# A change to a kernel

A Trainium2 kernel in raw Bass. Each change is traced through the code before it is run; then its result is given, and at the end why.

## The inputs

From the reference program:

~~~python
kernel_name = 'mk_lm_tower_d1_tok_ids256_r4_29c906'
~~~

The reference program's inputs, by name, type and shape:

~~~text
x: int32 [8, 512]
L0_tok_token_emb: float32 [8000, 64]
L0_tok_instr_emb: float32 [1024, 64]
L0_tok_arg_emb: float32 [1024, 64]
L0_tok_gamma: float32 [64]
L0_tok_beta: float32 [64]
L0_attn_Wcq: float32 [64, 96]
L0_attn_q_norm_w: float32 [96]
L0_attn_Wq_nope: float32 [96, 512]
L0_attn_Wq_rope: float32 [96, 1024]
L0_attn_Wckv: float32 [64, 32]
L0_attn_kv_norm_w: float32 [32]
L0_attn_Wk_nope: float32 [32, 512]
L0_attn_Wv: float32 [32, 512]
L0_attn_Wk_rope: float32 [64, 64]
L0_attn_W_imp: float32 [64, 1]
L0_attn_Wsel_k: float32 [64, 1536]
L0_attn_Wsel_v: float32 [64, 512]
L0_attn_Wwin_k: float32 [64, 1536]
L0_attn_Wwin_v: float32 [64, 512]
L0_attn_Wgate: float32 [64, 3]
L0_attn_Wproj: float32 [512, 64]
L0_ffn_router_w: float32 [8, 64]
L0_ffn_w1: float32 [8, 64, 64]
L0_ffn_b1: float32 [8, 64]
L0_ffn_w2: float32 [8, 64, 64]
L0_ffn_b2: float32 [8, 64]
~~~

## The kernel

This version passes the check below. Parts that the changes do not touch are left out, as marked.

~~~python
import concourse.bass as bass
from concourse import mybir
from contextlib import ExitStack
B, T, C = 8, 512, 64
P = 128
NT = T // P
TILES = B * NT
NH, NOPE, ROPE, VD = 16, 32, 64, 32
HD = NOPE + ROPE
CQ, CKV = 96, 32
KEEP = 128
QW = NOPE + ROPE + NOPE
LAT = CQ + CKV + ROPE
# ... lines 14 to 18 left out
PSCALE = 2.0 ** 15
K_ID, K_MASK, K_COS, K_SIN, K_IOTA, K_DESC, K_STK, K_END = 0, 128, 384, 704, 1024, 1152, 1164, 1228
# ... lines 21 to 25 left out
def tower(nc, d, out):
    fp32, bf16, fp16, i32 = mybir.dt.float32, mybir.dt.bfloat16, mybir.dt.float16, mybir.dt.int32
    ALU, ACT, AX = mybir.AluOpType, mybir.ActivationFunctionType, mybir.AxisListType
    ds = bass.ds
    ctx = ExitStack()
    with ctx:
        def sb(name, shape, dt=fp32):
            return ctx.enter_context(nc.sbuf_tensor(name, shape, dt))
# ... lines 34 to 38 left out
        ident = cst[:, K_ID:K_ID + P]
        cos5 = cst[:, K_COS:K_COS + 5 * ROPE].rearrange("p (t r) -> p t r", t=5)
        sin5 = cst[:, K_SIN:K_SIN + 5 * ROPE].rearrange("p (t r) -> p t r", t=5)
# ... lines 42 to 80 left out
        xn_all = sb("xn_all", [P, TILES * C])
        xnT_all = sb("xnT_all", [P, B * T])
# ... lines 83 to 95 left out
        vall = sb("vall", [P, 9, NH * VD])
# ... lines 97 to 109 left out
        xn_b = sb("xn_b", [P, NT, C])
        xnT_b = sb("xnT_b", [P, T])
# ... lines 112 to 115 left out
        k1T = sb("k1T", [P, 2, T], fp16)
# ... lines 117 to 119 left out
        qs = [sb(f"qs{i}", [P, NT, QW]) for i in range(2)]
        kk = [sb(f"kk{i}", [P, 5, P]) for i in range(2)]
        work = big[:].rearrange("p a n -> p (a n)")
        NPR, NRT, NOB = 7 * P, 2 * 5 * ROPE, NT * 3 * VD
        pr = [work[:, i * NPR:(i + 1) * NPR] for i in range(2)]
        pT = [work[:, (2 + i) * NPR:(3 + i) * NPR].bitcast(fp16).rearrange("p (c n) -> p c n", c=2) for i in range(2)]
        rt = [work[:, 4 * NPR + i * NRT:4 * NPR + (i + 1) * NRT].rearrange("p (a t r) -> p a t r", a=2, t=5)
# ... lines 127 to 136 stand in the diff
        qkinv = sb("qkinv", [P, 3])
        kfix = sb("kfix", [P, 1])
        unscale = sb("unscale", [P, 1])
# ... lines 140 to 149 left out
        S = [ps(f"S{i}", [P, 1024]) for i in range(2)]
        PT = ps("PT", [P, 1024])
        O = ps("O", [P, 512])
        X = ps("X", [P, 512])
        s = {n: sem(n) for n in [
            "ld_x", "ld_cst", "ld_w", "ld_wimp", "gathered0", "gathered1", "gathered2", "kconst",
            "dve_chain", "pool_chain", "act_chain", "pe_chain",
# ... lines 157 to 168 stand in the diff
            "ffn_h", "ffn_gelu", "ffn_cb", "ffn_hs", "ffn_y", "ffn_yT", "ffn_back", "ffn_out1", "ffn_out", "stored"]}
# ... lines 170 to 176 left out
                self.eng.wait_ge(self.sem, self.n)
# ... lines 178 to 187 stand in the diff
            return b * NX + len(LEAD)
# ... lines 189 to 191 left out
        def _(sp):
# ... lines 193 to 211 left out
            for dst, name in ((wkw_raw, "L0_attn_Wwin_k"), (wks_raw, "L0_attn_Wsel_k")):
                src = d[name].rearrange("c (h r) -> c h r", h=NH)
# ... lines 214 to 236 left out
            def load_ranks(b):
                sp.dma_start(rank_b[:], rankT[:, ds(b, 1), :].rearrange("p a t -> p (a t)")).then_inc(s["ld_rank"], 16)
            def load_rows(b):
                sp.dma_start(xnT_b[0:C], xnT_all[0:C, ds(b * T, T)]).then_inc(s["ld_xnT"], 16)
            load_latents(0)
# ... lines 242 to 259 stand in the diff
                sp.dma_start(out_v[ds(b, 1)].rearrange("a p t c -> (a p) t c"),
                             h_all[:, ds(b * NT * C, NT * C)].rearrange("p (t c) -> p t c", t=NT)).then_inc(s["stored"], 16)
            sp.wait_ge(s["stored"], 16 * B)
        @block.gpsimd
        def _(g):
            ch = Chain(g, "pool_chain")
            g.memset(ones[:], 1.0).then_inc(s["kconst"], 1)
# ... lines 267 to 273 stand in the diff
                g.memset(vh[i][:, 1, :, VD:VD + 1], 0.0).then_inc(s["ones_col"], 1)
            g.sem_inc(s["osum_done"], 2)
            g.memset(b2[:], 0.0).then_inc(s["kconst"], 1)
            g.memset(pairsel_in[:], 0.0).then_inc(s["kconst"], 1)
            g.sem_inc(s["xn_row"], 1)
            g.sem_inc(s["xn_kept"], 16)
            g.sem_inc(s["t2_up"], 32)
            g.wait_ge(s["idx_ready"], 1)
            tables = [d["L0_tok_token_emb"], d["L0_tok_instr_emb"], d["L0_tok_arg_emb"]]
            for b in range(B):
                for t in range(NT):
                    for a in range(3):
# ... lines 286 to 289 left out
                        ).then_inc(s[f"gathered{[b_lo <= b < b_hi for b_lo, b_hi in PARTS].index(True)}"], 16)
# ... lines 291 to 297 stand in the diff
                    g.tensor_tensor(krc[i], kr[:, half * hb + i], cos5[:, 0:NT, :], ALU.mult)
                    last = g.tensor_tensor(krs[i], kr[:, half * hb + i], sin5[:, 0:NT, :], ALU.mult)
# ... lines 300 to 305 left out
            g.wait_ge(s["lat_rsqrt"], 1)
# ... lines 307 to 357 stand in the diff
                g.nop(nofuse=True)
                h3 = h_all[:, ds(i * (NT * C), NT * C)].rearrange("p (t c) -> p t c", t=NT)
                g.tensor_scalar(lnr[:], lnmv[:, :, 1], 1e-5, None, ALU.add).then_inc(s["ln_pool"], 1)
# ... lines 361 to 364 left out
                g.tensor_tensor(x3, x3, lnr[:].unsqueeze(2).to_broadcast([P, NT, C]), ALU.mult).then_inc(s["xn_row"], 1)
# ... lines 366 to 383 left out
                last.then_inc(s["comb_ready"], 1)
# ... lines 385 to 409 stand in the diff
            ch.link(g.tensor_tensor(b2_rest[:], b2[:], b2_parts[:, 0, 0:C], ALU.subtract))
            ch.link(g.tensor_copy(b2_parts[:, 1, 0:C], b2_rest[:]))
            g.tensor_tensor(b2_parts[:, 2, 0:C], b2_rest[:], b2_parts[:, 1, 0:C], ALU.subtract)
            g.memset(lat_f[:, 1024:1024 + 3 * T], 0.0)
# ... lines 414 to 420 stand in the diff
            normalise(B - 1, xn_all[:, (B - 1) * NT * C:].rearrange("p (t c) -> p t c", t=NT))
            weight_parts(B - 1, B, 2)
        @block.scalar
        def _(act):
            def copy(dst, src):
                return nc.scalar.activation(dst, src, ACT.Copy)
            act.sem_inc(s["x_evac"], 1)
            act.sem_inc(s["probs_ready"], 2)
            k = 0
            for b_lo, b_hi in PARTS:
# ... lines 431 to 438 left out
                for b in range(b_lo, b_hi):
                    for k2 in range(2):
                        act.wait_ge(s["lat_psum"], 2 * b + k2 + 1)
                        src = [S[1], PT][b % 2][:, 512 * k2:512 * k2 + 2 * (LAT + 3)].rearrange("p (t c) -> p t c", t=2)
# ... lines 443 to 454 left out
            nc.scalar.activation(gate_all[:], gate_all[:], ACT.Exp).then_inc(s["gexp_out"], 1)
# ... lines 456 to 467 stand in the diff
                act.wait_ge(s["max_ready"], U + 1)
                act.wait_ge(s["pT_psum"], U + 1)
                for k, (lo, n) in enumerate(((0, n1), (4 * P, n2), (5 * P, n3))):
# ... lines 471 to 485 stand in the diff
                    if rows is not None and t == 2:
                        i = 2 if lo == 0 else 3
                        last = copy(xnT_b[0:C, i * P:(i + 1) * P], PT[0:C, 3 * P:4 * P] if lo == 0 else ZT[0:C])
# ... lines 489 to 509 stand in the diff
                        value(b + 1, (t - 2) * 2)
                    if last < 2 or t < 1:
                        probs(u + 3, (t + 3) % NT, b, U + t + 3)
                    if last == 1 and nxt is None and t == 1:
                        route_exp(0, B - 1, 1)
# ... lines 515 to 518 left out
            def value(b, i):
                act.wait_ge(s["v_psum"], b * 9 + i + 1)
                if i < 4:
# ... lines 522 to 532 stand in the diff
                    evac(k1n[:], X[:, 0:T], x)
# ... lines 534 to 553 stand in the diff
                if not first:
                    attended(2)
# ... lines 556 to 574 stand in the diff
                last_heads(b, nxt)
# ... lines 576 to 613 left out
        def _(dve):
# ... lines 615 to 667 left out
            v.tensor_copy(wrow[:, 8:9], wrow[:, 3:4]).then_inc(s["wrow_ready"], 1)
# ... lines 669 to 679 stand in the diff
            for raw, buf in ((wvw_raw, wvwh), (wvs_raw, wvsh)):
# ... lines 681 to 683 left out
            v.scalar_tensor_tensor(wvh[0:CKV, 1], wv[0:CKV], vscale[0:CKV, 1:2], wvh[0:CKV, 0], ALU.mult, ALU.subtract).then_inc(s["wv_scaled"], 1)
# ... lines 685 to 688 left out
                v.tensor_copy(buf[C:P, 1], buf[0:C, 1]).then_inc(s["wv_scaled"], 1)
# ... lines 690 to 699 left out
                v.tensor_copy(buf[C:P, 1], buf[0:C, 1]).then_inc(s["wqk_split"], 1)
# ... lines 701 to 723 left out
            for i, (b_lo, b_hi) in enumerate(PARTS):
                n0, n1 = b_lo * NT, b_hi * NT
# ... lines 726 to 754 left out
                v.scalar_tensor_tensor(cqT[0:CQ, 1, :], X[0:CQ, 0:T], 1.0, cqT[0:CQ, 0, :], ALU.mult, ALU.subtract).then_inc(s["x_low"], 1)
            def split_rows(b):
                dve.wait_ge(s["ld_xnT"], b * 16 + 16)
                v.tensor_copy(xh[0:C], xnT_b[0:C]).then_inc(s["x_rows"], 1)
                dve.wait_ge(s["x_rows"], b * 2 + 1)
                v.tensor_tensor(xh[C:P], xnT_b[0:C], xh[0:C], ALU.subtract).then_inc(s["x_rows"], 1)
            def split_selected(b, x):
                dve.wait_ge(s["x_evac"], x + 2)
                v.tensor_copy(selh[0:C], selxT[0:C]).then_inc(s["x_sel"], 1)
                dve.wait_ge(s["x_sel"], b * 2 + 1)
                v.tensor_tensor(selh[C:P], selxT[0:C], selh[0:C], ALU.subtract).then_inc(s["x_sel"], 1)
# ... lines 766 to 786 left out
            v.tensor_copy(rankT[:], S[0][:, 0:NT * B].rearrange("p (t b) -> p b t", t=NT)).then_inc(s["phaseA"], 1)
# ... lines 788 to 799 stand in the diff
                par = u % 2
                n1, n2, n3 = kblocks(t)
# ... lines 802 to 818 left out
            def value(b, i):
                dve.wait_ge(s["v_psum"], b * 9 + i + 1)
                if i < 4:
                    v.tensor_scalar(vall[:, i, :], VBANK[i % 4], qkinv[:, 2:3], None, ALU.mult).then_inc(s["v_dve"], 1)
                else:
                    v.tensor_copy(vall[:, i, :], VBANK[i % 4]).then_inc(s["v_dve"], 1)
# ... lines 825 to 834 left out
            def choose(b_lo, b_hi, step, k):
                n0, n1 = b_lo * NT, b_hi * NT
# ... lines 837 to 870 left out
            def split_keys(b, x):
# ... lines 872 to 874 left out
                v.scalar_tensor_tensor(k1T[:, 1, :], k1n[:], qkscale[:, 2:3], k1T[:, 0, :], ALU.mult, ALU.subtract).then_inc(s["k1_moved"], 1)
            def turn(b, H, p, last, nxt=None, rows=None):
# ... lines 877 to 890 stand in the diff
                    if last < 2 or t < 3:
                        take_lo(u + 1, (t + 1) % NT, U + t + 1)
                    if rows is not None and t == 1:
                        row_stats(rows)
                    if nxt is None and last == 1:
                        choose(0, B - 1, t, 1)
                    if nxt is None and last == 2 and t < 2:
                        choose(0, B - 1, t + 4, 1)
                    if nxt is not None and last == 2 and t >= 2:
                        if t == 2:
                            dve.wait_ge(s["v_split"], H + 1)
                        value(b + 1, (t - 2) * 2 + 1)
                combine(p, b, H)
# ... lines 904 to 982 left out
# ... lines 983 to 988 stand in the diff
            for a, src in enumerate((xf, instr, argsf)):
# ... lines 990 to 1040 left out
            def x_wait(x):
                pe.wait_ge(s["x_evac"], x + 1)
            def q_proj(h, x):
                x_wait(x)
                pe.nop(nofuse=True)
                for t in range(NT):
                    for c, a in ((0, 0), (0, 1), (1, 0)):
                        last = mm(X[:, t * QW:(t + 1) * QW], cqT[:, c, t * P:(t + 1) * P],
                                  wqh[:, a].rearrange("c h q -> c (h q)")[:, ds(h * QW, QW)], start=(c + a == 0), stop=(c == 1))
                last.then_inc(s["x_ready"], 1)
            def k_proj(h, x):
# ... lines 1052 to 1057 left out
                for a in range(2):
# ... lines 1059 to 1080 stand in the diff
                    x_wait(x)
                    pe.wait_ge(s["ld_lat"], b * 32 + 32)
                    for t in range(NT):
                        last = tp(X[0:CQ, t * P:(t + 1) * P], lat_b[:, t, 0:CQ], ident)
# ... lines 1085 to 1091 stand in the diff
                elif kind == "sel":
                    x_wait(x)
                    pe.wait_ge(s["onehot_ready"], b + 1)
                    for t in range(NT):
# ... lines 1096 to 1101 stand in the diff
                    pe.wait_ge(s["x_rows"], b * 2 + 2)
                    pe.wait_ge(s["x_sel"], b * 2 + 2)
                    k_proj(int(kind[2]), x)
            def scores(u, t, par, U):
# ... lines 1106 to 1119 stand in the diff
                src = pr[u % 2]
                if rows is not None and t == 1:
                    pe.wait_ge(s["xn_row"], rows + 2)
                    pe.nop(nofuse=True)
                    turn_rows(0, 2)
                    turn_rows(1, 3)
                if rows is not None and t in (0, 2):
                    pe.nop(nofuse=True)
                if rows is not None and t == 2:
                    turn_rows(2, 3)
                    turn_rows(3, 7)
                if rows is not None and t == 0:
# ... lines 1132 to 1139 stand in the diff
            def values(u, t, p, U, first):
                pe.wait_ge(s["pT_sb"], U + 2)
# ... lines 1142 to 1153 left out
                last.then_inc(s["pv_done"], 1)
            def turn(h, H, xb, p, last, b=None, nxt=None, rows=None):
# ... lines 1156 to 1180 stand in the diff
                        value(b, (t - 2) * 2)
                        value(b, (t - 2) * 2 + 1)
                    values(u, t, p, U + t, H)
            def value(b, i):
                if i >= 4 and i % 2 == 0:
                    pe.wait_ge(s["v_act"], b * 5 + (i - 4) // 2 + 1)
                if i >= 4 and i % 2 == 1:
                    pe.wait_ge(s["v_dve"], b * 4 + (i - 5) // 2 + 1)
                if i == 0:
                    pe.wait_ge(s["k1_moved"], b * 2 + 2)
                if i < 4:
                    for c, a in ((0, 0), (0, 1), (1, 0)):
                        last = mm(VBANK[i % 4], k1T[:, c, i * P:(i + 1) * P], wvh[:, a], start=(c + a == 0), stop=(c == 1))
                elif i < 8:
                    for a in range(2):
                        last = mm(VBANK[i % 4], xh[:, (i - 4) * P:(i - 3) * P], wvwh[:, a], start=(a == 0), stop=(a == 1))
                else:
                    for a in range(2):
                        last = mm(VBANK[i % 4], selh[:], wvsh[:, a], start=(a == 0), stop=(a == 1))
                last.then_inc(s["v_psum"], 1)
            def behind(b, nxt, H, first):
                def attended(c):
                    if c >= 2:
                        pe.wait_ge(s[["oT_act", "oT_dve"][c % 2]], (b - 1) * 2 + 1)
# ... lines 1205 to 1219 stand in the diff
                    attended(0)
# ... lines 1221 to 1228 stand in the diff
                    attended(3)
# ... lines 1230 to 1241 left out
                last.then_inc(s["attn_psum"], 1)
# ... lines 1243 to 1249 stand in the diff
                    pe.wait_ge(s["t2_up"], 32 * (b + 2))
                for c in chunks:
# ... lines 1252 to 1254 left out
                    half = slice((c % 2) * C, (c % 2) * C + C)
                    mm(S[c // 2][:, (c % 2) * 512:(c % 2) * 512 + 512], w1[half, c // 2].rearrange("i e o -> i (e o)"),
                       xnT_all[half, b * T:(b + 1) * T], start=True, stop=True).then_inc(s["ffn_h"], 1)
# ... lines 1258 to 1270 stand in the diff
# ... lines 1271 to 1273 left out
            with pe.Fori(0, B - 1) as b:
# ... lines 1275 to 1286 stand in the diff
            def turn_weights(k, rows):
# ... lines 1288 to 1419 left out
~~~

## The check

Each version is built for the chip and then run in the instruction-level simulator with its race detector on. The run must end, and the outputs must be finite and agree with the reference within bounds. A version can fail by a data race, a semaphore race, a deadlock, NaN or inf, wrong values, a read of memory that it has not written, or a refusal by the build. The simulator fills memory that was never written with NaN and refuses most reads of bytes that still belong to an earlier tile.

## Change 1, to the kernel above

~~~diff
--- before.py
+++ after.py
@@ -127,10 +127,10 @@
               for i in range(2)]
         obr = [work[:, 4 * NPR + 2 * NRT + i * NOB:4 * NPR + 2 * NRT + (i + 1) * NOB].rearrange("p (t k d) -> p t k d", t=NT, k=3)
                for i in range(2)]
-        qT = [sb(f"qT{i}", [P, T]) for i in range(2)]
+        qparts = sb("qparts", [P, 2, NT, QW], fp16)
+        kparts = sb("kparts", [P, 2, 5, P], fp16)
         qh = [sb(f"qh{i}", [P, 2, T], fp16) for i in range(2)]
-        kwT = [sb(f"kwT{i}", [P, T]) for i in range(2)]
-        ksT = [sb(f"ksT{i}", [P, KEEP]) for i in range(2)]
+        kh = [sb(f"kh{i}", [P, 2, 5 * P], fp16) for i in range(2)]
         vh = [sb(f"vh{i}", [P, 2, 9, VD + 1], fp16) for i in range(2)]
         wrow = sb("wrow", [P, 11])
         vscale = sb("vscale", [P, 2])
@@ -157,12 +157,12 @@
             "pos_ready", "posT", "idx_ready", "emb_summed", "var_ready", "std_ready", "xn_ready",
             "xnT_psum", "xnT_sb", "lat_psum", "lat_sb", "lat_rsqrt", "lat_done", "imp_sb", "imp_psum", "rank_ready", "rank_psum", "rank_sb",
             "gsum_psum", "gexp_in", "gexp_out", "wq_scaled", "wT_psum", "wT_sb", "wabs_psum", "wabs_sb",
-            "phaseA", "zero_rows", "wrow_ready", "wbound_psum", "wv_scaled", "wqk_split", "q_high", "q_split", "x_low", "x_rows", "x_sel", "ones_col",
+            "phaseA", "zero_rows", "wrow_ready", "wbound_psum", "wv_scaled", "wqk_split", "q_high", "q_split", "k_high", "k_split", "q_turned", "k_turned", "x_low", "x_rows", "x_sel", "ones_col",
             "ld_lat", "ld_rank", "ld_xnT", "onehot_ready", "k1_moved",
             "v_psum", "v_act", "v_dve", "v_high", "v_split",
             "scores_ready", "max_ready", "probs_ready", "pT_psum", "pT_hi", "pT_sb", "pv_done", "comb_done",
             "coef_chain", "osum_part", "osum_done",
-            "x_ready", "x_evac", "rope_tmp", "rope_q", "rope_k",
+            "x_ready", "x_evac", "rope_tq", "rope_tk", "rope_q", "rope_k",
             "oT_psum", "oT_act", "oT_dve", "attn_psum", "h_done",
             "ld_ffn", "ln_chain", "ln_stats", "ln_pool", "xn_row", "t2_psum", "t2_sb", "t2_up", "xn_kept", "rl_psum", "rl_sb",
             "rexp_in", "rexp_out", "comb", "part_chain", "comb_ready", "pairsel_ready", "cT_psum", "cT_sb",
@@ -178,10 +178,10 @@
         VBANK = [S[0][:, 0:512], S[0][:, 512:1024], S[1][:, 0:512], S[1][:, 512:1024]]
         ZT = PT[:, 7 * P:8 * P]
         TBANK = [X[0:C, :], S[0][0:C, 0:512]]
-        LEAD = ["cq", "k1", "qp0", "qp1", "sel", "kp0", "kp1", "qT0", "kT0", "sT0", "qT1"]
-        NX = (NH - 2) * 4 + 1 + len(LEAD)
+        LEAD = ["cq", "qp0", "sel", "k1", "kp0", "qp1", "kp1"]
+        NX = (NH - 2) * 2 + len(LEAD)
         def x_index(p, kind):
-            return 4 * p + ["kT", "qp", "kp", "qT"].index(kind)
+            return 2 * p + ["kp", "qp"].index(kind)
         def x_lead(kind):
             return LEAD.index(kind) - len(LEAD)
         def xbase(b):
@@ -242,18 +242,45 @@
             load_rows(0)
             sp.wait_ge(s["phaseA"], 1)
             load_ranks(0)
+            def turn_keys(par, H):
+                sp.wait_ge(s["k_split"], H + 1)
+                sp.nop(nofuse=True)
+                sp.wait_ge(s["scores_ready"], H * NT + NT)
+                sp.nop(nofuse=True)
+                sp.dma_start_transpose(out=kh[par][:].rearrange("p a (t n) -> p (a t) n", n=P),
+                                       in_=kparts[:].rearrange("p a t n -> p (a t n)")).then_inc(s["k_turned"], 16)
+            def turn_queries(par, H):
+                sp.wait_ge(s["q_split"], H + 1)
+                sp.nop(nofuse=True)
+                sp.wait_ge(s["scores_ready"], H * NT + NT)
+                sp.nop(nofuse=True)
+                sp.dma_start_transpose(out=qh[par][:].rearrange("p a (t n) -> p (a t) n", n=P),
+                                       in_=qparts[:].rearrange("p a t n -> p (a t n)")).then_inc(s["q_turned"], 16)
+            def turn_first(b):
+                turn_queries(0, b * NH)
+                turn_keys(0, b * NH)
+                turn_queries(1, b * NH + 1)
+                turn_keys(1, b * NH + 1)
             with sp.Fori(0, B - 1) as b:
-                sp.wait_ge(s["x_ready"], xbase(b) + x_lead("sel") + 1)
+                turn_first(b)
                 load_latents(b + 1)
                 load_ranks(b + 1)
-                sp.wait_ge(s["x_ready"], xbase(b) + x_index(NH - 3, "kp") + 1)
                 load_rows(b + 1)
-            for b in range(B - 1):
-                sp.wait_ge(s["xn_row"], b + 2)
-                sp.dma_start(xn_all[:, b * NT * C:(b + 1) * NT * C].rearrange("p (t c) -> p t c", t=NT), xn_b[:]).then_inc(s["xn_kept"], 16)
-                sp.wait_ge(s["rl_psum"], b + 1)
+                with sp.Fori(0, NH // 2 - 1) as hp:
+                    for par in range(2):
+                        turn_keys(par, b * NH + hp * 2 + (par + 2))
+                        turn_queries(par, b * NH + hp * 2 + (par + 2))
+            turn_first(B - 1)
+            for hp in range(NH // 2 - 1):
+                turn_keys(0, (B - 1) * NH + hp * 2 + 2)
+                turn_queries(0, (B - 1) * NH + hp * 2 + 2)
+                sp.wait_ge(s["xn_row"], hp + 2)
+                sp.dma_start(xn_all[:, hp * NT * C:(hp + 1) * NT * C].rearrange("p (t c) -> p t c", t=NT), xn_b[:]).then_inc(s["xn_kept"], 16)
+                turn_keys(1, (B - 1) * NH + hp * 2 + 3)
+                turn_queries(1, (B - 1) * NH + hp * 2 + 3)
+                sp.wait_ge(s["rl_psum"], hp + 1)
                 for half in range(2):
-                    sp.dma_start(xnT_all[half * C:half * C + C, b * T:(b + 1) * T], xnT_b[0:C]).then_inc(s["t2_up"], 16)
+                    sp.dma_start(xnT_all[half * C:half * C + C, hp * T:(hp + 1) * T], xnT_b[0:C]).then_inc(s["t2_up"], 16)
             out_v = out.rearrange("b (t p) c -> b p t c", p=P)
             with sp.Fori(0, B) as b:
                 sp.wait_ge(s["ffn_out"], b + 1)
@@ -267,7 +294,9 @@
             g.memset(wknBD[:], 0.0).then_inc(s["kconst"], 1)
             g.memset(wimp[:], 0.0).then_inc(s["kconst"], 1)
             for i in range(2):
-                g.memset(kk[i][:, :, 0:NOPE], 0.0).then_inc(s["kconst"], 1)
+                g.memset(kparts[:, i, :, 0:NOPE], 0.0).then_inc(s["kconst"], 1)
+            g.sem_inc(s["q_turned"], 16)
+            g.sem_inc(s["k_turned"], 16)
             g.memset(lat_all[:, :, LAT:LATP], 0.0).then_inc(s["kconst"], 1)
             for i in range(2):
                 g.memset(vh[i][:, 0, :, VD:VD + 1], 1.0).then_inc(s["ones_col"], 1)
@@ -291,7 +320,8 @@
             kr = lat_all[:, :, CQ + CKV:LAT].rearrange("p (b t) r -> p b t r", b=B)
             hf, hb = ROPE // 2, B // 2
             krc, krs = ([buf[i // 2].rearrange("p (b t r) -> p b t r", b=2, t=NT)[:, i % 2] for i in range(hb)]
-                        for buf in ([q[:].rearrange("p t q -> p (t q)") for q in qs], [q[:] for q in qT]))
+                        for buf in ([q[:].rearrange("p t q -> p (t q)") for q in qs],
+                                    [q[:].rearrange("p a n -> p (a n)").bitcast(fp32) for q in qh]))
             for half in range(2):
                 g.wait_ge(s["lat_sb"], B * (half + 1))
                 for i in range(hb):
@@ -307,51 +337,61 @@
             for lo, hi, f in ((0, CQ, st[:, 2, 0:TILES]), (CQ, P, st[:, 2, TILES:])):
                 g.tensor_tensor(lat_all[:, :, lo:hi], lat_all[:, :, lo:hi],
                                 f.unsqueeze(2).to_broadcast([P, TILES, hi - lo]), ALU.mult).then_inc(s["lat_done"], 1)
-            def rope(src, tmp, done, tiles, base_tmp):
+            def rope(src, tmp, part, done, tiles, n):
                 v = src[:, 0:tiles, NOPE:HD]
                 g.tensor_tensor(tmp[:, 0, 0:tiles, :], v, cos5[:, 0:tiles, :], ALU.mult)
-                g.tensor_tensor(tmp[:, 1, 0:tiles, :], v, sin5[:, 0:tiles, :], ALU.mult).then_inc(s["rope_tmp"], 1)
-                g.wait_ge(s["rope_tmp"], base_tmp)
+                g.tensor_tensor(tmp[:, 1, 0:tiles, :], v, sin5[:, 0:tiles, :], ALU.mult).then_inc(part, 1)
+                g.wait_ge(part, n)
                 hf = ROPE // 2
                 g.tensor_tensor(src[:, 0:tiles, NOPE:NOPE + hf], tmp[:, 0, 0:tiles, 0:hf], tmp[:, 1, 0:tiles, hf:ROPE], ALU.subtract)
                 g.tensor_tensor(src[:, 0:tiles, NOPE + hf:HD], tmp[:, 0, 0:tiles, hf:ROPE], tmp[:, 1, 0:tiles, 0:hf], ALU.add).then_inc(done, 1)
             def rope_q(par, b, hh, x):
                 g.wait_ge(s["x_evac"], x + 2)
-                rope(qs[par], rt[0], s["rope_q"], NT, b * (2 * NH) + hh * 2 + 1)
+                rope(qs[par], rt[0], s["rope_tq"], s["rope_q"], NT, b * NH + hh + 1)
             def rope_k(par, b, hh, x):
                 g.wait_ge(s["x_evac"], x + 2)
-                rope(kk[par], rt[1], s["rope_k"], 5, b * (2 * NH) + hh * 2 + 2)
-            def split_query(par, b, hh, x):
-                g.wait_ge(s["x_evac"], x + 2)
+                rope(kk[par], rt[1], s["rope_tk"], s["rope_k"], 5, b * NH + hh + 1)
+            def split_query(par, b, hh):
+                H = b * NH + hh
+                g.wait_ge(s["rope_q"], H + 1)
                 g.nop(nofuse=True)
-                g.tensor_copy(qh[par][:, 0, :], qT[par][:]).then_inc(s["q_high"], 1)
-                g.wait_ge(s["q_high"], b * NH + hh + 1)
+                g.wait_ge(s["q_turned"], H * 16 + 16)
                 g.nop(nofuse=True)
-                g.tensor_tensor(qh[par][:, 1, :], qT[par][:], qh[par][:, 0, :], ALU.subtract).then_inc(s["q_split"], 1)
+                g.tensor_copy(qparts[:, 0], qs[par][:]).then_inc(s["q_high"], 1)
+                g.wait_ge(s["q_high"], H + 1)
+                g.nop(nofuse=True)
+                g.tensor_tensor(qparts[:, 1], qs[par][:], qparts[:, 0], ALU.subtract).then_inc(s["q_split"], 1)
+            def split_key(par, b, hh):
+                H = b * NH + hh
+                g.wait_ge(s["rope_k"], H + 1)
+                g.nop(nofuse=True)
+                g.wait_ge(s["k_turned"], H * 16 + 16)
+                g.nop(nofuse=True)
+                g.tensor_copy(kparts[:, 0, :, NOPE:P], kk[par][:, :, NOPE:P]).then_inc(s["k_high"], 1)
+                g.wait_ge(s["k_high"], H + 1)
+                g.nop(nofuse=True)
+                g.tensor_tensor(kparts[:, 1, :, NOPE:P], kk[par][:, :, NOPE:P], kparts[:, 0, :, NOPE:P], ALU.subtract).then_inc(s["k_split"], 1)
+            def query(par, b, hh, x):
+                rope_q(par, b, hh, x)
+                split_query(par, b, hh)
+            def key(par, b, hh, x):
+                rope_k(par, b, hh, x)
+                split_key(par, b, hh)
             def branch_sum(par, b, hh):
                 g.wait_ge(s["comb_done"], b * NH + hh + 2)
                 g.wait_ge(s["osum_done"], b * NH + hh + 2)
                 g.tensor_tensor(osum[:], obr[par][:, :, 0, :], obr[par][:, :, 1, :], ALU.add).then_inc(s["osum_part"], 1)
                 g.wait_ge(s["osum_part"], b * NH + hh + 1)
                 g.tensor_tensor(o_b[:, :, ds(hh * VD, VD)], osum[:], obr[par][:, :, 2, :], ALU.add).then_inc(s["osum_done"], 1)
-            def split_values(par, b, hh):
-                V = vall[:, :, ds(hh * VD, VD)]
-                g.tensor_copy(vh[par][:, 0, :, 0:VD], V).then_inc(s["v_high"], 1)
+            def low_values(par, b, hh):
                 g.wait_ge(s["v_high"], b * NH + hh + 1)
                 g.nop(nofuse=True)
-                g.tensor_tensor(vh[par][:, 1, :, 0:VD], V, vh[par][:, 0, :, 0:VD], ALU.subtract).then_inc(s["v_split"], 1)
-            def split_first(b):
-                g.wait_ge(s["v_act"], b * 5 + 5)
-                g.wait_ge(s["v_dve"], b * 4 + 4)
-                g.nop(nofuse=True)
-                split_values(0, b, 0)
-            rope_q(0, 0, 0, xbase(0) + x_lead("qp0"))
-            rope_k(0, 0, 0, xbase(0) + x_lead("kp0"))
-            rope_q(1, 0, 1, xbase(0) + x_lead("qp1"))
-            rope_k(1, 0, 1, xbase(0) + x_lead("kp1"))
-            split_query(0, 0, 0, xbase(0) + x_lead("qT0"))
-            split_first(0)
-            split_query(1, 0, 1, xbase(0) + x_lead("qT1"))
+                g.tensor_tensor(vh[par][:, 1, :, 0:VD], vall[:, :, ds(hh * VD, VD)], vh[par][:, 0, :, 0:VD], ALU.subtract).then_inc(s["v_split"], 1)
+            query(0, 0, 0, xbase(0) + x_lead("qp0"))
+            key(0, 0, 0, xbase(0) + x_lead("kp0"))
+            query(1, 0, 1, xbase(0) + x_lead("qp1"))
+            low_values(0, 0, 0)
+            key(1, 0, 1, xbase(0) + x_lead("kp1"))
             def normalise(i, x3):
                 g.wait_ge(s["ln_stats"], i + 1)
                 g.wait_ge(s["xn_kept"], i * 16 + 16)
@@ -385,25 +425,22 @@
             def heads(b, rows=False):
                 with g.Fori(0, NH // 2 - 1) as hp:
                     for par in range(2):
-                        split_values(1 - par, b, hp * 2 + (par + 1))
-                        rope_q(par, b, hp * 2 + (par + 2), xbase(b) + hp * 8 + x_index(par, "qp"))
-                        rope_k(par, b, hp * 2 + (par + 2), xbase(b) + hp * 8 + x_index(par, "kp"))
+                        key(par, b, hp * 2 + (par + 2), xbase(b) + hp * 4 + x_index(par, "kp"))
+                        query(par, b, hp * 2 + (par + 2), xbase(b) + hp * 4 + x_index(par, "qp"))
                         if rows and par == 0:
                             normalise(hp, xn_b[:])
-                        split_query(par, b, hp * 2 + (par + 2), xbase(b) + hp * 8 + x_index(par, "qT"))
+                        low_values(1 - par, b, hp * 2 + (par + 1))
                         branch_sum(par, b, hp * 2 + par)
             with g.Fori(0, B - 1) as b:
                 heads(b)
-                split_values(1, b, NH - 1)
+                query(0, b + 1, 0, xbase(b + 1) + x_lead("qp0"))
+                low_values(1, b, NH - 1)
                 branch_sum(0, b, NH - 2)
-                rope_q(0, b + 1, 0, xbase(b + 1) + x_lead("qp0"))
-                rope_k(0, b + 1, 0, xbase(b + 1) + x_lead("kp0"))
-                rope_q(1, b + 1, 1, xbase(b + 1) + x_lead("qp1"))
+                key(0, b + 1, 0, xbase(b + 1) + x_lead("kp0"))
+                query(1, b + 1, 1, xbase(b + 1) + x_lead("qp1"))
                 branch_sum(1, b, NH - 1)
-                rope_k(1, b + 1, 1, xbase(b + 1) + x_lead("kp1"))
-                split_query(0, b + 1, 0, xbase(b + 1) + x_lead("qT0"))
-                split_first(b + 1)
-                split_query(1, b + 1, 1, xbase(b + 1) + x_lead("qT1"))
+                low_values(0, b + 1, 0)
+                key(1, b + 1, 1, xbase(b + 1) + x_lead("kp1"))
             g.wait_ge(s["ld_ffn"], 16 * 24)
             ch.link(g.memset(b2_parts[:], 0.0))
             ch.link(g.tensor_copy(b2_parts[:, 0, 0:C], b2[:]))
@@ -414,7 +451,7 @@
             ch.link(g.tensor_copy(pairsel[:], pairsel_in[:]))
             g.sem_inc(s["pairsel_ready"], 1)
             heads(B - 1, True)
-            split_values(1, B - 1, NH - 1)
+            low_values(1, B - 1, NH - 1)
             branch_sum(0, B - 1, NH - 2)
             branch_sum(1, B - 1, NH - 1)
             weight_parts(0, B - 1, 1)
@@ -456,12 +493,17 @@
             def evac(dst, src, x):
                 act.wait_ge(s["x_ready"], x + 1)
                 copy(dst, src).then_inc(s["x_evac"], 1)
-            def evac_q(par, x):
+            def evac_q(par, x, H=None):
+                if H is not None:
+                    act.wait_ge(s["q_split"], H)
                 evac(qs[par][:], X[:, 0:512].rearrange("p (t q) -> p t q", t=NT), x)
-            def evac_k(par, x):
-                act.wait_ge(s["x_ready"], x + 1)
-                nc.scalar.activation(kk[par][:, :, NOPE:P], X[:, 0:5 * HD].rearrange("p (t q) -> p t q", t=5), ACT.Copy,
-                                     scale=kfix[:]).then_inc(s["x_evac"], 1)
+            def evac_k(par, x, H=None):
+                if H is not None:
+                    act.wait_ge(s["k_split"], H)
+                evac(kk[par][:, :, NOPE:P], X[:, 0:5 * HD].rearrange("p (t q) -> p t q", t=5), x)
+            def high_values(par, b, hh):
+                act.wait_ge(s["pv_done"], (b * NH + hh) * NT - 2)
+                copy(vh[par][:, 0, :, 0:VD], vall[:, :, ds(hh * VD, VD)]).then_inc(s["v_high"], 1)
             def probs(u, t, b, U):
                 n1, n2, n3 = kblocks(t)
                 par = u % 2
@@ -471,15 +513,13 @@
                     last = nc.scalar.activation(pr[par][:, lo:lo + n], S[par][:, lo:lo + n], ACT.Exp,
                                                 bias=negm[par][:, k:k + 1], scale=-1.0)
                 last.then_inc(s["probs_ready"], 1)
-            def take_hi(u, t, U, keys=None, rows=None):
+            def take_hi(u, t, U, rows=None):
                 par = u % 2
                 n1, n2, n3 = kblocks(t)
                 act.wait_ge(s["pT_psum"], U + 3)
                 act.wait_ge(s["pv_done"], U + 1)
                 for lo, n in ((0, n1), (4 * P, P + n3)):
                     last = nc.scalar.activation(pT[par][:, 0, lo:lo + n], PT[:, lo:lo + n], ACT.Copy, scale=PSCALE)
-                    if lo > 0 and keys is not None:
-                        last = copy(keys, ZT)
                     if rows is not None and t == 1 and lo == 0:
                         act.wait_ge(s["t2_up"], rows * 32 + 32)
                         last = copy(xnT_b[0:C, 0:2 * P], PT[0:C, 2 * P:4 * P])
@@ -489,21 +529,20 @@
                     if rows is not None and t == 0 and lo == 0:
                         last = copy(logits[:, ds(rows * (NT * NE), NT * NE)], PT[:, P:P + NT * NE])
                     last.then_inc(s["pT_hi"], 1)
-            def turn(b, U, xb, p, last, nxt=None, rows=None):
+            def turn(b, h, xb, p, last, nxt=None, rows=None):
+                H = b * NH + h
+                U = H * NT
                 for t in range(NT):
                     u = p * NT + t
-                    if t == 0 and last < 2:
-                        evac(kwT[1 - p][:], X[:, 0:T], xb + x_index(0, "kT"))
-                    if t == 1 and last < 1:
-                        evac_q(p, xb + x_index(0, "qp"))
-                    if t == 2 and last < 1:
-                        evac_k(p, xb + x_index(0, "kp"))
-                    if t == 3 and last < 1:
-                        evac(qT[p][:], X[:, 0:T], xb + x_index(0, "qT"))
-                    if nxt is not None and last in (1, 2):
-                        lead(LEAD[:7], (t - 1 if last == 1 else t + 3), nxt)
+                    if t == 0 and last < 1:
+                        evac_k(p, xb + x_index(0, "kp"), H + 1)
+                        evac_q(p, xb + x_index(0, "qp"), H + 1)
+                    if t == 2 and last < 2:
+                        high_values(1 - p, b, h + 1)
+                    if nxt is not None:
+                        lead(t if last == 1 else t + 4, nxt, b * NH + NH)
                     if last < 2 or t < 3:
-                        take_hi(u + 1, (t + 1) % NT, U + t + 1, ksT[1 - p][:] if t == 0 and last < 2 else None, rows)
+                        take_hi(u + 1, (t + 1) % NT, U + t + 1, rows)
                     if nxt is not None and last == 2 and t >= 2:
                         if t == 2:
                             act.wait_ge(s["v_split"], b * NH + NH)
@@ -522,11 +561,10 @@
                     nc.scalar.activation(vall[:, i, :], VBANK[i % 4], ACT.Copy, scale=qkinv[:, 2:3]).then_inc(s["v_act"], 1)
                 else:
                     copy(vall[:, i, :], VBANK[i % 4]).then_inc(s["v_act"], 1)
-            def lead(kinds, i, nxt):
-                if not 0 <= i < len(kinds):
+            def lead(i, nxt, H=None):
+                if i >= len(LEAD):
                     return
-                kind = kinds[i]
-                x = nxt + LEAD.index(kind)
+                kind, x = LEAD[i], nxt + i
                 if kind == "cq":
                     evac(cqT[0:CQ, 0, :], X[0:CQ, 0:T], x)
                 elif kind == "k1":
@@ -534,20 +572,19 @@
                 elif kind == "sel":
                     evac(selxT[0:C], X[0:C, 0:KEEP], x)
                 elif kind[:2] == "qp":
-                    evac_q(int(kind[2]), x)
+                    evac_q(int(kind[2]), x, H)
                 elif kind[:2] == "kp":
-                    evac_k(int(kind[2]), x)
+                    evac_k(int(kind[2]), x, H)
             def behind(b, nxt, U, first):
                 def attended(c):
                     act.wait_ge(s["oT_psum"], (b - 1) * 4 + c + 1)
                     copy(oT[:, c, :], PT[:, 0:512]).then_inc(s["oT_act"], 1)
-                evac(qT[0][:], X[:, 0:T], nxt + LEAD.index("qT0"))
                 value(b, 4)
-                evac(kwT[0][:], X[:, 0:T], nxt + LEAD.index("kT0"))
                 value(b, 6)
-                evac(ksT[0][:], X[:, 0:KEEP], nxt + LEAD.index("sT0"))
                 value(b, 8)
-                evac(qT[1][:], X[:, 0:T], nxt + LEAD.index("qT1"))
+                act.wait_ge(s["v_dve"], b * 4 + 4)
+                act.wait_ge(s["v_act"], b * 5 + 5)
+                copy(vh[0][:, 0, :, 0:VD], vall[:, :, 0:VD]).then_inc(s["v_high"], 1)
                 if not first:
                     attended(0)
                 probs(0, 0, b, U)
@@ -556,19 +593,18 @@
                 probs(1, 1, b, U + 1)
                 take_hi(0, 0, U)
                 probs(2, 2, b, U + 2)
-            for i in range(7):
-                lead(LEAD, i, 0)
+            for i in range(len(LEAD)):
+                lead(i, 0)
             value(0, 0)
             value(0, 2)
             behind(0, 0, 0, True)
             def heads(b, rows=False):
                 with act.Fori(0, NH // 2 - 1) as hp:
                     for p in range(2):
-                        turn(b, b * (NH * NT) + hp * 8 + p * NT, xbase(b) + hp * 8 + p * 4, p, 0,
-                             rows=hp if rows and p == 1 else None)
+                        turn(b, hp * 2 + p, xbase(b) + hp * 4 + p * 2, p, 0, rows=hp if rows and p == 1 else None)
             def last_heads(b, nxt):
                 for p in range(2):
-                    turn(b, b * (NH * NT) + (NH - 2 + p) * NT, xbase(b) + (NH - 2 + p) * 4, p, 1 + p, nxt)
+                    turn(b, NH - 2 + p, None, p, 1 + p, nxt)
             with act.Fori(0, B - 1) as b:
                 heads(b)
                 nxt = xbase(b + 1) - len(LEAD)
@@ -669,11 +705,12 @@
             dve.wait_ge(s["wbound_psum"], 1)
             v.tensor_scalar(vscale[:, 0:1], PT[:, 0:1], 8.0 / PSCALE, 1e-30, ALU.mult, ALU.max)
             v.tensor_scalar(qkinv[:, 0:1], PT[:, 1:2], 20.0 / PSCALE, 1e-6, ALU.mult, ALU.max)
-            v.tensor_scalar(qkinv[:, 1:2], PT[:, 2:3], 10.0 / PSCALE, 1e-30, ALU.mult, ALU.max)
+            v.tensor_scalar(qkinv[:, 1:2], PT[:, 2:3], 10.0 / PSCALE, 1e-6, ALU.mult, ALU.max)
             L(v.tensor_scalar(qkinv[:, 2:3], PT[:, 3:4], 16.0 / PSCALE, 6.0 / PSCALE, ALU.mult, ALU.add))
             v.tensor_tensor(kfix[:], qkinv[:, 0:1], qkinv[:, 1:2], ALU.mult)
             L(v.tensor_tensor(unscale[:], qkinv[:, 0:1], qkinv[:, 2:3], ALU.mult))
             v.tensor_scalar(unscale[:], unscale[:], -1.0, None, ALU.mult)
+            v.tensor_scalar(kfix[:], kfix[:], -1.0, None, ALU.mult)
             v.reciprocal(vscale[:, 1:2], vscale[:, 0:1])
             L(v.reciprocal(qkscale[:], qkinv[:]))
             v.tensor_scalar(wvh[0:CKV, 0], wv[0:CKV], vscale[0:CKV, 1:2], None, ALU.mult)
@@ -788,12 +825,12 @@
             def maxima(u, t, U):
                 par = u % 2
                 n1, n2, n3 = kblocks(t)
-                dve.wait_ge(s["scores_ready"], U + 1)
+                dve.wait_ge(s["scores_ready"], U + 9)
                 dve.nop(nofuse=True)
                 for k, (lo, n, m) in enumerate(((0, n1, mask_c[:, T - n1:T]), (4 * P, n2, mask_c[:, 0:n2]),
                                                 (5 * P, n3, mask_w[:, 2 * P - n3:2 * P]))):
                     z = S[par][:, lo:lo + n]
-                    last = v.tensor_tensor_reduce(out=z, in0=z, in1=m, scale=unscale[:] if k == 0 else -1.0, scalar=3.0e38, op0=ALU.add, op1=ALU.min,
+                    last = v.tensor_tensor_reduce(out=z, in0=z, in1=m, scale=unscale[:] if k == 0 else kfix[:], scalar=3.0e38, op0=ALU.add, op1=ALU.min,
                                                   accum_out=negm[par][:, k:k + 1])
                 last.then_inc(s["max_ready"], 1)
             def take_lo(u, t, U):
@@ -877,14 +914,13 @@
                 U = H * NT
                 for t in range(NT):
                     u = p * NT + t
-                    if nxt is not None and last == 1 and t == 1:
+                    if nxt is not None and last == 1 and t == 0:
                         low_cq(nxt + LEAD.index("cq"))
                     if nxt is not None and last == 2 and t == 1:
-                        dve.wait_ge(s["scores_ready"], U + NT)
+                        dve.wait_ge(s["scores_ready"], U + NT + 8)
                         split_keys(b + 1, nxt + LEAD.index("k1"))
                     if nxt is not None and last == 1 and t == 3:
                         split_rows(b + 1)
-                    if nxt is not None and last == 2 and t == 2:
                         split_selected(b + 1, nxt + LEAD.index("sel"))
                     if last < 2 or t < 1:
                         maxima(u + 3, (t + 3) % NT, U + t + 3)
@@ -983,6 +1019,7 @@
         def _(pe):
             mm, tp = nc.tensor.matmul, nc.tensor.transpose
             pe.sem_inc(s["pv_done"], 2)
+            pe.sem_inc(s["scores_ready"], 8)
             pe.sem_inc(s["pT_psum"], 2)
             pe.wait_ge(s["ld_cst"], 16)
             pe.wait_ge(s["pos_ready"], 1)
@@ -1059,22 +1096,6 @@
                     last = mm(X[:, NT * HD:5 * HD], selh[:], wks[:, a].rearrange("c h q -> c (h q)")[:, ds(h * HD, HD)],
                               start=(a == 0), stop=(a == 1))
                 last.then_inc(s["x_ready"], 1)
-            def q_turn(par, x, H):
-                x_wait(x)
-                pe.wait_ge(s["rope_q"], H + 1)
-                for t in range(NT):
-                    last = tp(X[:, t * P:(t + 1) * P], qs[par][:, t, :], ident)
-                last.then_inc(s["x_ready"], 1)
-            def k_turn(par, x, H):
-                x_wait(x)
-                pe.wait_ge(s["rope_k"], H + 1)
-                for t in range(NT):
-                    last = tp(X[:, t * P:(t + 1) * P], kk[par][:, t, :], ident)
-                last.then_inc(s["x_ready"], 1)
-            def s_turn(par, x, H):
-                x_wait(x)
-                pe.wait_ge(s["rope_k"], H + 1)
-                tp(X[:, 0:P], kk[par][:, 4, :], ident).then_inc(s["x_ready"], 1)
             def lead(kind, b, nxt):
                 x = nxt + LEAD.index(kind)
                 if kind == "cq":
@@ -1085,7 +1106,6 @@
                     last.then_inc(s["x_ready"], 1)
                 elif kind == "k1":
                     x_wait(x)
-                    pe.wait_ge(s["x_low"], b + 1)
                     for t in range(NT):
                         last = tp(X[:, t * P:(t + 1) * P], lat_b[:, t, CQ:LATP], ident)
                     last.then_inc(s["x_ready"], 1)
@@ -1096,6 +1116,7 @@
                         last = mm(X[0:C, 0:KEEP], xn_b[:, t, :], onehot[:, t, :], start=(t == 0), stop=(t == NT - 1))
                     last.then_inc(s["x_ready"], 1)
                 elif kind[:2] == "qp":
+                    pe.wait_ge(s["x_low"], b + 1)
                     q_proj(int(kind[2]), x)
                 elif kind[:2] == "kp":
                     pe.wait_ge(s["ld_xnT"], b * 16 + 16)
@@ -1106,14 +1127,14 @@
                 pe.wait_ge(s["probs_ready"], U + 1)
                 z = S[u % 2]
                 n1, n2, n3 = kblocks(t)
-                q = qT[par][:, t * P:(t + 1) * P]
-                for c, a in ((0, 0), (0, 1), (1, 0)):
-                    mm(z[:, 0:n1], qh[par][:, c, t * P:(t + 1) * P], k1T[:, a, 0:n1], start=(c + a == 0), stop=(c == 1))
-                mm(z[:, 4 * P:5 * P], q, ksT[par][:], start=True, stop=True)
-                mm(z[:, 5 * P:5 * P + n3], q, kwT[par][:, (t + 1) * P - n3:(t + 1) * P], start=True, stop=True).then_inc(s["scores_ready"], 1)
+                for lo, n, keys in ((0, n1, k1T[:, :, 0:n1]), (4 * P, n2, kh[par][:, :, NT * P:5 * P]),
+                                    (5 * P, n3, kh[par][:, :, (t + 1) * P - n3:(t + 1) * P])):
+                    for c, a in ((0, 0), (0, 1), (1, 0)):
+                        last = mm(z[:, lo:lo + n], qh[par][:, c, t * P:(t + 1) * P], keys[:, a, :], start=(c + a == 0), stop=(c == 1))
+                last.then_inc(s["scores_ready"], 1)
             def turn_rows(i, block):
                 return tp(PT[0:C, block * P:(block + 1) * P], xn_b[:, i, :], ident)
-            def turn_probs(u, t, U, keys=None, rows=None):
+            def turn_probs(u, t, U, rows=None):
                 pe.wait_ge(s["probs_ready"], U + 3)
                 pe.wait_ge(s["pT_sb"], U + 1)
                 n1, n2, n3 = kblocks(t)
@@ -1132,8 +1153,6 @@
                     for i in range(NT):
                         last = mm(PT[:, P + i * NE:P + (i + 1) * NE], xnT_b[:, i * P:(i + 1) * P], rwT[:], start=True, stop=True)
                     last.then_inc(s["rl_psum"], 1)
-                if keys is not None:
-                    tp(ZT, kk[keys][:, 4, :], ident)
                 for lo in list(range(0, n1, P)) + list(range(4 * P, 5 * P + n3, P)):
                     last = tp(PT[:, lo:lo + P], src[:, lo:lo + P], ident)
                 last.then_inc(s["pT_psum"], 1)
@@ -1156,25 +1175,20 @@
                 U = H * NT
                 for t in range(NT):
                     u = p * NT + t
-                    if last < 2 and t == 0:
-                        k_turn(1 - p, xb + x_index(0, "kT"), H + 1)
-                    if last < 1 and t == 1:
-                        q_proj(h + 2, xb + x_index(0, "qp"))
-                    if last < 1 and t == 2:
+                    if last < 1 and t == 0:
                         k_proj(h + 2, xb + x_index(0, "kp"))
-                    if last < 1 and t == 3:
-                        q_turn(p, xb + x_index(0, "qT"), H + 2)
-                    i = t - 1 if last == 1 else t + 3
-                    if nxt is not None and 0 <= i < 7:
+                    i = t if last == 1 else t + 4
+                    if nxt is not None and i < len(LEAD):
                         lead(LEAD[i], b, nxt)
                     if last < 2 or t < 1:
                         if t == 1:
-                            pe.wait_ge(s["x_evac"], xb + x_index(0, "kT") + 2)
-                            pe.wait_ge(s["pT_hi"], 2 * U + 4)
-                            pe.wait_ge(s["q_split"], H + 2)
+                            pe.wait_ge(s["k_turned"], H * 16 + 48)
+                            pe.wait_ge(s["q_turned"], H * 16 + 48)
                         scores(u + 3, (t + 3) % NT, p if t < 1 else 1 - p, U + t + 3)
+                    if last < 1 and t == 0:
+                        q_proj(h + 2, xb + x_index(0, "qp"))
                     if last < 2 or t < 3:
-                        turn_probs(u + 1, (t + 1) % NT, U + t + 1, 1 - p if t == 0 and last < 2 else None, rows)
+                        turn_probs(u + 1, (t + 1) % NT, U + t + 1, rows)
                     if nxt is None and last == 2 and t in (1, 2):
                         hidden(0, (2 * t - 2, 2 * t - 1))
                     if nxt is not None and last == 2 and t >= 2:
@@ -1205,15 +1219,8 @@
                     for t in range(NT):
                         last = tp(PT[:, (c % 2) * 512 + t * P:(c % 2) * 512 + (t + 1) * P], o_b[:, t, c * P:(c + 1) * P], ident)
                     last.then_inc(s["oT_psum"], 1)
-                q_turn(0, nxt + LEAD.index("qT0"), H)
-                value(b, 4)
-                value(b, 5)
-                k_turn(0, nxt + LEAD.index("kT0"), H)
-                value(b, 6)
-                value(b, 7)
-                s_turn(0, nxt + LEAD.index("sT0"), H)
-                value(b, 8)
-                q_turn(1, nxt + LEAD.index("qT1"), H + 1)
+                for i in range(4, 9):
+                    value(b, i)
                 if not first:
                     pe.wait_ge(s["osum_done"], H + 2)
                     pe.wait_ge(s["pT_sb"], H * NT + 1)
@@ -1221,8 +1228,8 @@
                     attended(1)
                 pe.wait_ge(s["v_act"], b * 5 + 5)
                 pe.wait_ge(s["v_dve"], b * 4 + 4)
-                pe.wait_ge(s["q_split"], H + 1)
-                pe.wait_ge(s["x_evac"], nxt + LEAD.index("sT0") + 2)
+                pe.wait_ge(s["k_turned"], H * 16 + 32)
+                pe.wait_ge(s["q_turned"], H * 16 + 32)
                 scores(0, 0, 0, H * NT)
                 if not first:
                     attended(2)
@@ -1243,7 +1250,7 @@
             def heads(b, rows=False):
                 with pe.Fori(0, NH // 2 - 1) as hp:
                     for p in range(2):
-                        turn(hp * 2 + p, b * NH + hp * 2 + p, xbase(b) + hp * 8 + p * 4, p, 0,
+                        turn(hp * 2 + p, b * NH + hp * 2 + p, xbase(b) + hp * 4 + p * 2, p, 0,
                              rows=hp if rows and p == 1 else None)
             def hidden(b, chunks=(0, 1, 2, 3), between=None):
                 if 0 in chunks and b < B - 1:
@@ -1258,13 +1265,13 @@
                     if c == 1 and between is not None:
                         between()
             pe.wait_ge(s["wqk_split"], 2)
-            for kind in LEAD[:4]:
+            for kind in LEAD[:2]:
                 lead(kind, 0, 0)
             pe.wait_ge(s["rank_ready"], 1)
             for t in range(NT):
                 last = tp(S[0][:, t * B:(t + 1) * B], rankm[:, t * P:(t + 1) * P], cst[0:B, 0:B])
             last.then_inc(s["rank_psum"], 1)
-            for kind in LEAD[4:7]:
+            for kind in LEAD[2:]:
                 lead(kind, 0, 0)
             pe.wait_ge(s["wv_scaled"], 3)
             pe.wait_ge(s["ones_col"], 4)
@@ -1275,12 +1282,12 @@
                 heads(b)
                 nxt = xbase(b + 1) - len(LEAD)
                 for p in range(2):
-                    turn(NH - 2 + p, b * NH + (NH - 2 + p), xbase(b) + (NH - 2 + p) * 4, p, 1 + p, b + 1, nxt)
+                    turn(NH - 2 + p, b * NH + (NH - 2 + p), None, p, 1 + p, b + 1, nxt)
                 behind(b + 1, nxt, (b + 1) * NH, False)
                 pe.wait_ge(s["h_done"], b + 1)
             heads(B - 1, True)
             for p in range(2):
-                turn(NH - 2 + p, B * NH - 2 + p, xbase(B - 1) + (NH - 2 + p) * 4, p, 1 + p)
+                turn(NH - 2 + p, B * NH - 2 + p, None, p, 1 + p)
             def part_rows(b):
                 k = (0, 4, 7)[sum(b >= e for e in (4, 7))]
                 return slice(32 * (b - k), 32 * (b - k) + 3 * NE), slice((0, 1, 2)[(0, 4, 7).index(k)] * T, (0, 1, 2)[(0, 4, 7).index(k)] * T + T)
~~~

### Trace

1. The diff in order.
- Buffers: `qT`, `kwT` and `ksT` go; `qparts`, `kparts` and `kh`, all fp16, arrive.
- Semaphores: `k_high`, `k_split`, `q_turned`, `k_turned` are new, and `rope_tmp` splits into `rope_tq` and `rope_tk`.
- `LEAD` shrinks to 7 entries in a new order; `NX` becomes 14*2+7=35.
- SP gains `turn_keys`/`turn_queries` (DMA transposes) and folds the row DMAs into the last batch.
- Pool splits keys and queries into the parts; the high half of the values moves to ACT.
- ACT's `evac_k` loses its scale. DVE uses a negated `kfix`, `U + 9`, and moved lead splits.
- PE loses its q/k transposes, credits `scores_ready` with 8, and all three score blocks are fp16 hi/lo.

2. Space. Removed per partition: 2*2048 + 2*2048 + 2*512 = 9216 bytes. Added: 2048 + 2560 + 2*2560 = 9728. Growth is 512 bytes. The scratch `krs` now views `qh` as fp32: 2*512 fp16 gives 512 fp32, the old `qT` size.

3. Is a transpose legal? Source `qparts` is [128, 1024] fp16, destination `qh` viewed as [128, 8, 128]; keys are [128, 1280] into [128, 10, 128]. The Trainium skill's DMA page asks for HWDGE, an SBUF destination, 2-byte data and partitions in multiples of 16; all hold. It also warns that transposes from two streams corrupt each other; every printed transpose is on SP, so there is one stream.

4. Can a transpose read a half-written part, or can Pool overwrite a part under it? SP waits `q_split >= H+1`, set by the low-half subtract, which follows `q_high`. Pool waits `q_turned >= H*16+16`. With the credit of 16, H=0 passes at 16, H=1 needs 32 (transpose 0 complete), H=127 needs 2048 (transpose 126). Transpose H+1 cannot be issued before the split that waits for transpose H, so only one transfer is ever in flight per semaphore, and a mixed partial count cannot satisfy a wait. The key side has the same arithmetic. The zero columns 0:32 of `kparts` come from Pool's memset before `split_key`, and `split_key` writes only `NOPE:P`; `kk`'s columns 0:32 are no longer read.

5. Can a transpose overwrite `kh[par]` or `qh[par]` under the scores? SP waits `scores_ready >= 4H+4`. With the credit of 8, head H-2's last score brings the count to 8+4(H-2)+4 = 4H+4, exactly. H=0 and H=1 need 4 and 8, covered by the credit. PE's turn at `t == 1` waits for H*16+48, the credit plus transposes 0..H+1; `behind` waits H*16+32, transposes 0..H. Both are exact.

6. The `scores_ready` shift: `maxima` now waits U+9, which is 8 plus U+1; the `split_keys` wait becomes U+NT+8. These agree.

7. X indices. A turn uses kp at 2p and qp at 2p+1, and Pool adds `hp*4`. Batch 0, hp=0, par=1: 7+2=9 for kp; PE gives `xbase+2+0`=9. Last trip, hp=6, par=1: 7+24+2=33, qp 34; the next batch's lead starts at 35. `x_evac` begins at 1, so x+2 means x evacuated. `xb=None` is used only under `last < 1`, never in the last two turns.

8. X has two readers for cq, ACT and DVE. Now qp0 follows cq; its `x_low` wait moved with it (`pe.wait_ge(s["x_low"], b + 1)` under qp), so PE does not overwrite X before DVE's low half.

9. Reuse of `kk`/`qs`. `evac_k` waits `k_split >= H+1`, the split of the head that used that parity; at a batch end NH*(b+1) covers both parities. Does this close a cycle? In a turn, PE issues k_proj, scores, q_proj; ACT evacuates k, then q, then takes probabilities. Scores at t=0 need probabilities U+1, issued by ACT in the previous turn. Head h's split was done by Pool around turn h-2, and needs the transpose of h-1, released by scores of h-3. No cycle.

10. Values. `high_values` waits `pv_done >= 4H-2`; with the initial 2, head H-2's four products give 2+4(H-1) = 4H-2. In `behind` the ACT copy has no such wait, but the preceding `take_hi` with U+3 of head 15 required `pv_done >= 4*H15+4`, which covers head 14 (4*H15+2). Pool's low half waits `v_high`, and the overwrite of `vall` still waits for all of `v_split`.

11. Batch boundary. Pool order is query0, low 15, sum 14, key0, query1, sum 15, low 0, key1. query1 needs transpose q0, which SP issues first in `turn_first`. low 0 needs ACT's copy in `behind`, after the value evacuations, none of which waits on key1. Scores of head 0 need only q0 and k0; head 1's keys are wanted at turn 0, `t == 1`. It advances.

12. SP loads. The old waits on `x_ready` are gone. `turn_first(b)` ends after `k_split` for head 1, hence after kp1's projection, the last lead; cq, sel and k1 have been read. `xnT_b` is released if `k_proj` reads only the split `xh`; lines 1052 to 1057 are left out, though the wait on `x_rows` beside the call fits.

13. Last batch on SP. After head 2hp+2 it waits `xn_row >= hp+2`, set by Pool's normalise directly after query 2hp+2. That needs nothing SP issues later. `rl_psum >= hp+1` comes in turn 2hp+1, whose needed head 2hp+2 is already turned. Seven trips match B-1=7.

14. Scale. X holds keys divided by `qkinv[1]`, queries by `qkinv[0]`; their product times `kfix` restores them, and the new negation matches the old -1.0. The negation follows the linked `unscale` multiply, hence the finished `kfix`. The keys are bounded near the 2^15 target, with about a factor of two left between that bound and fp16's maximum.

15. Moved leads. sel now runs in turn 14 at t=2 and before k1. Could DVE's `onehot`, or its first `split_keys`, come too late? Those calls lie in lines 904 to 982, left out. In the printed turn, `split_selected` at turn 14, t=3 follows ACT's sel at t=2, and `split_keys` at turn 15, t=1 follows k1 at turn 14, t=3.

16. Weighing: no printed line yields a fault. The riskiest new access is the transpose into `kh`/`qh`, closed by `sp.wait_ge(s["scores_ready"], H * NT + NT)` with its credit of 8. The remaining risk is a deadlock over the reordered lead in hidden DVE lines, and the unseen `k_proj` operand. The forecast is a pass.

Verdict before the run: it passes the check (chance of passing: 73 in 100).

### Result

The version passed the check. It also gave the right result on a Trainium2 chip.

## Why change 1 passed

A near version failed with a data race:

~~~text
RaceCondition: Single-core race (core 0)
READ(vall) without proper synchronization with prior op WRITE(vall) which is Activation instruction #123, but this READ is only synchronized with Activation instructions through #122.
Prior Instruction I-1526 : ACT Activation wait:S[v_psum]>=7 out=[dt.float32@vall_set+3072:[[4608, 128], [1, 512]]] in=[dt.float32@S1_set:[[1024, 128], [1, 512]], 0, 1, 0] func=ActivationFunctionType.Copy  update:S[v_act]++1
Current Instruction I-1530 : ACT Activation wait:S[v_dve]>=4 out=[dt.float16@vh0_set:[[594, 128], [33, 9], [1, 32]]] in=[dt.float32@vall_set:[[4608, 128], [512, 9], [1, 32]], 0, 1, 0] func=ActivationFunctionType.Copy  update:S[v_high]++1
~~~

From that version to this one:

~~~diff
--- before.py
+++ after.py
@@ -503,5 +503,4 @@
                 evac(kk[par][:, :, NOPE:P], X[:, 0:5 * HD].rearrange("p (t q) -> p t q", t=5), x)
             def high_values(par, b, hh):
-                act.wait_ge(s["v_dve"], b * 4 + 4)
                 act.wait_ge(s["pv_done"], (b * NH + hh) * NT - 2)
                 copy(vh[par][:, 0, :, 0:VD], vall[:, :, ds(hh * VD, VD)]).then_inc(s["v_high"], 1)
@@ -585,4 +584,5 @@
                 value(b, 8)
                 act.wait_ge(s["v_dve"], b * 4 + 4)
+                act.wait_ge(s["v_act"], b * 5 + 5)
                 copy(vh[0][:, 0, :, 0:VD], vall[:, :, 0:VD]).then_inc(s["v_high"], 1)
                 if not first:
~~~

The most fragile place is `behind` on ACT. `value(b, 4)`, `value(b, 6)` and `value(b, 8)` write rows of `vall`; then, on the same engine, `copy(vh[0][:, 0, :, 0:VD], vall[:, :, 0:VD])` reads all nine rows.

The line that keeps it right is `act.wait_ge(s["v_act"], b * 5 + 5)`. Each batch gives five ACT increments (rows 0, 2, 4, 6, 8), so the count means that all five writes have completed.

The near version had only the `v_dve` wait there. Its message names I-1526, which waits `v_psum` >= 7 and writes at offset 3072 = 6*512, row 6, against I-1530, the copy. ACT was known complete only through #122. That fits row 4: PE waits `v_act` >= 3 before row 8's product, and ACT waits for that product. Row 8 was likely exposed too; the message names only row 6.

The deciding rule, that issue order on one engine does not make a read after a write safe, comes from the message for this pair. The Trainium skill's VectorE page supports it: AWS's compiler treats a same-engine read after write as needing a semaphore.

Later, `high_values` needs neither wait: ACT has already passed both counts for that batch in `behind`.

The trace in hindsight. The forecast was right. The transpose handshake of steps 4 and 5 recounts correctly: 8+4(H-2)+4 = 4H+4, and 2048 at H=127.

Step 10 came nearest to the real risk but tested only `vh` reuse through `pv_done`, Pool's wait on `v_high` and the release of `vall`. It never asked whether ACT's own writes to `vall` were complete before ACT's copy, so `act.wait_ge(s["v_act"], b * 5 + 5)` was left untested.

Steps 12 and 15 rested in part on left-out lines (`k_proj`, the DVE lead calls), and step 14 on unseen scaling lines. The pass settles the feared deadlock and `k_proj` operand for this run, and the chip result was right as well.

To carry over. When a change moves a copy onto the engine that also produces part of its input, check for a wait on that engine's own completion count, up to the last write, as well as for the other engine's.
